# Query/key hi-lo split done straight from PSUM, operands interleaved in one tensor, and attention ticks and DMA queues rearranged

A Trainium2 kernel in raw Bass, reviewed for correctness before it was run.

## The reference

~~~python
import numpy as np
import jax
import jax.numpy as jnp
def _softmax(x, axis=-1):
    return jax.nn.softmax(x, axis=axis)
def _gelu(x):
    return jax.nn.gelu(x, approximate=True)
def _silu(x):
    return jax.nn.silu(x)
def _sigmoid(x):
    return jax.nn.sigmoid(x)
def _layernorm(x, axis=-1, eps=1e-05):
    m = jnp.mean(x, axis=axis, keepdims=True)
    v = jnp.var(x, axis=axis, keepdims=True)
    return (x - m) / jnp.sqrt(v + eps)
def _scatter_add(tgt, idx, src, axis=0):
    return tgt.at[idx].add(src)
def _segment_sum(src, seg, n):
    return jax.ops.segment_sum(src, seg, n)
kernel_name = 'mk_xattn_ffn_d1_seqx_r8_ce7f29'
def setup_inputs(seed: int=0):
    np.random.seed(seed)
    _w = jnp.asarray
    def _rec_inputs():
        import jax
        import jax.numpy as jnp
        _rk = jax.random.key(seed)
        x = 7.22e-05 + 1 * jax.random.normal(jax.random.fold_in(_rk, 1), (8, 256, 128), jnp.float32)
        _lenS = 256 - jax.random.randint(jax.random.fold_in(_rk, 7), (8,), 0, max(1, 256 // 4) + 1, jnp.int32)
        _lenS2 = 256 - jax.random.randint(jax.random.fold_in(_rk, 8), (8,), 0, max(1, 256 // 4) + 1, jnp.int32)
        _ctx_1024P = jax.random.normal(jax.random.fold_in(_rk, 11), (8, 16, 128), jnp.float32)
        _ctx_1024c = jax.random.dirichlet(jax.random.fold_in(_rk, 511), 0.3 * jnp.ones((16,), jnp.float32), (8, 256))
        _ctx_1024t = jnp.einsum('bsk,bkd->bsd', _ctx_1024c, _ctx_1024P)
        _ctx_1024t = _ctx_1024t * jax.lax.rsqrt(jnp.mean(jnp.square(_ctx_1024t)) + 1e-12) * 0.953939
        ctx_1024 = 4.13588e-05 + 0.999923 * (_ctx_1024t + 0.3 * jax.random.normal(jax.random.fold_in(_rk, 611), (8, 256, 128), jnp.float32))
        return (x, ctx_1024)
    x, ctx_1024 = _rec_inputs()
    def _L0_xattn_setup():
        import jax, jax.numpy as jnp
        import numpy as np
        EMBED = 128
        HEADS = 16
        HEAD_DIM = EMBED // HEADS
        key = jax.random.key(seed)
        ks = jax.random.split(key, 11)
        B, S, E = (4, 256, EMBED)
        scale = 1.0 / np.sqrt(E)
        inp = {'Q': jax.random.normal(ks[0], (B, S, E), jnp.float32), 'K': jax.random.normal(ks[1], (B, S, E), jnp.float32), 'V': jax.random.normal(ks[2], (B, S, E), jnp.float32), 'Wq': jax.random.normal(ks[3], (E, E), jnp.float32) * scale, 'Wk': jax.random.normal(ks[4], (E, E), jnp.float32) * scale, 'Wv': jax.random.normal(ks[5], (E, E), jnp.float32) * scale, 'Wo': jax.random.normal(ks[6], (E, E), jnp.float32) * scale, 'bq': jax.random.normal(ks[7], (E,), jnp.float32) * 0.01, 'bk': jax.random.normal(ks[8], (E,), jnp.float32) * 0.01, 'bv': jax.random.normal(ks[9], (E,), jnp.float32) * 0.01, 'bo': jax.random.normal(ks[10], (E,), jnp.float32) * 0.01}
        return inp
    _L0_xattn_all = _L0_xattn_setup()
    _L0_xattn_in = {k: v for k, v in _L0_xattn_all.items() if k in ('Wq', 'Wk', 'Wv', 'Wo', 'bq', 'bk', 'bv', 'bo')}
    del _L0_xattn_all
    def _L0_ffn_setup():
        import jax, jax.numpy as jnp
        import numpy as np
        H_DIM, E_DIM = (128, 64)
        N_SHARED, N_ROUTED, TOP_K = (2, 16, 4)
        B, S = (4, 256)
        key = jax.random.key(seed)
        ks = jax.random.split(key, 6)
        sc = 1.0 / np.sqrt(H_DIM)
        ec = 1.0 / np.sqrt(E_DIM)
        return {'x': jax.random.normal(ks[0], (B, S, H_DIM), dtype=jnp.float32), 'shared_up': jax.random.uniform(ks[1], (N_SHARED, E_DIM, H_DIM), jnp.float32, -sc, sc), 'shared_down': jax.random.uniform(ks[2], (N_SHARED, H_DIM, E_DIM), jnp.float32, -ec, ec), 'routed_up': jax.random.uniform(ks[3], (N_ROUTED, E_DIM, H_DIM), jnp.float32, -sc, sc), 'routed_down': jax.random.uniform(ks[4], (N_ROUTED, H_DIM, E_DIM), jnp.float32, -ec, ec), 'router_w': jax.random.uniform(ks[5], (N_ROUTED, H_DIM), jnp.float32, -sc, sc)}
    _L0_ffn_all = _L0_ffn_setup()
    _L0_ffn_in = {k: v for k, v in _L0_ffn_all.items() if k in ('shared_up', 'shared_down', 'routed_up', 'routed_down', 'router_w')}
    del _L0_ffn_all
    return {'x': x, 'ctx_1024': ctx_1024, 'L0_xattn_Wq': _L0_xattn_in['Wq'], 'L0_xattn_Wk': _L0_xattn_in['Wk'], 'L0_xattn_Wv': _L0_xattn_in['Wv'], 'L0_xattn_Wo': _L0_xattn_in['Wo'], 'L0_xattn_bq': _L0_xattn_in['bq'], 'L0_xattn_bk': _L0_xattn_in['bk'], 'L0_xattn_bv': _L0_xattn_in['bv'], 'L0_xattn_bo': _L0_xattn_in['bo'], 'L0_ffn_shared_up': _L0_ffn_in['shared_up'], 'L0_ffn_shared_down': _L0_ffn_in['shared_down'], 'L0_ffn_routed_up': _L0_ffn_in['routed_up'], 'L0_ffn_routed_down': _L0_ffn_in['routed_down'], 'L0_ffn_router_w': _L0_ffn_in['router_w']}
def reference(x, ctx_1024, L0_xattn_Wq, L0_xattn_Wk, L0_xattn_Wv, L0_xattn_Wo, L0_xattn_bq, L0_xattn_bk, L0_xattn_bv, L0_xattn_bo, L0_ffn_shared_up, L0_ffn_shared_down, L0_ffn_routed_up, L0_ffn_routed_down, L0_ffn_router_w):
    import jax
    import jax.numpy as jnp
    def _L0_xattn_ref(Q, K, V, Wq, Wk, Wv, Wo, bq, bk, bv, bo):
        import jax, jax.numpy as jnp
        import numpy as np
        EMBED = 128
        HEADS = 16
        HEAD_DIM = EMBED // HEADS
        B, S, E = Q.shape
        H, Dh = (HEADS, HEAD_DIM)
        q = (Q @ Wq.T + bq).reshape(B, S, H, Dh).transpose(0, 2, 1, 3)
        k = (K @ Wk.T + bk).reshape(B, S, H, Dh).transpose(0, 2, 1, 3)
        v = (V @ Wv.T + bv).reshape(B, S, H, Dh).transpose(0, 2, 1, 3)
        A = jnp.einsum('bhqd,bhkd->bhqk', q, k) / np.sqrt(Dh).astype(np.float32)
        causal = jnp.tril(jnp.ones((S, S), dtype=bool))
        A = jnp.where(causal, A, -jnp.inf)
        w = jax.nn.softmax(A, axis=-1)
        out = jnp.einsum('bhqk,bhkd->bhqd', w, v)
        out = out.transpose(0, 2, 1, 3).reshape(B, S, E)
        return out @ Wo.T + bo
    def _L0_ffn_ref(x, shared_up, shared_down, routed_up, routed_down, router_w):
        import jax, jax.numpy as jnp
        import numpy as np
        H_DIM, E_DIM = (128, 64)
        N_SHARED, N_ROUTED, TOP_K = (2, 16, 4)
        B, S = (4, 256)
        b, s, h = x.shape
        xt = x.reshape(-1, h)
        up_s = jnp.einsum('th,seh->tse', xt, shared_up)
        shared = jnp.einsum('tse,she->th', jax.nn.gelu(up_s, approximate=False), shared_down)
        probs = jax.nn.softmax(xt @ router_w.T, axis=-1)
        topk_p, topk_i = jax.lax.top_k(probs, TOP_K)
        gate = jnp.zeros_like(probs).at[jnp.arange(xt.shape[0])[:, None], topk_i].add(topk_p)
        up_r = jnp.einsum('th,reh->tre', xt, routed_up)
        act = jax.nn.gelu(up_r, approximate=False) * gate[:, :, None]
        routed = jnp.einsum('tre,rhe->th', act, routed_down)
        return (shared + routed).reshape(b, s, h)
    x = x + _L0_xattn_ref(_layernorm(x, axis=-1), ctx_1024, ctx_1024, L0_xattn_Wq, L0_xattn_Wk, L0_xattn_Wv, L0_xattn_Wo, L0_xattn_bq, L0_xattn_bk, L0_xattn_bv, L0_xattn_bo)
    x = x + _L0_ffn_ref(_layernorm(x, axis=-1), L0_ffn_shared_up, L0_ffn_shared_down, L0_ffn_routed_up, L0_ffn_routed_down, L0_ffn_router_w)
    return x
_drawn_inputs = setup_inputs
def setup_inputs(seed=0):
    import zlib
    import numpy as np
    out = dict(_drawn_inputs(seed))
    spreads = {}
    factors = {'L0_xattn_bq': 23.384, 'L0_xattn_bk': 64.0, 'L0_xattn_bv': 5.672, 'L0_xattn_bo': 5.415}
    for name, (base, spread) in spreads.items():
        noise = np.random.default_rng([zlib.crc32(name.encode()), seed]).standard_normal(out[name].shape)
        drawn = base * np.exp(spread * noise) if base else spread * noise
        out[name] = jnp.asarray(drawn.astype(out[name].dtype))
    for name, factor in factors.items():
        out[name] = (out[name] * factor).astype(out[name].dtype)
    return out
~~~

## The kernel before

This version passed the check below.

Parts that the change does not touch are left out, as marked.

~~~python
from contextlib import ExitStack
import numpy as np
import concourse.bass as bass
from concourse import mybir
F32 = mybir.dt.float32
F32R = mybir.dt.float32r
BF16 = mybir.dt.bfloat16
U32 = mybir.dt.uint32
ALU = mybir.AluOpType
ACT = mybir.ActivationFunctionType
AX = mybir.AxisListType.X
P = 128
BANK = 512
class Turn:
    def __init__(self, at, first, batches):
        self.at, self.first, self.batches = at, first, batches
    def batch(self, lag):
        c = self.at - lag
        return None if isinstance(c, int) and not 0 <= c < self.batches else c
    def side(self, lag):
        return (self.first - lag) % 2
def count(n):
    return max(n, 0) if isinstance(n, int) else n
def xattn_moe_kernel(nc, x, ctx_t, wq_t, wk_t, wv_t, wo_t, bq, bk, bv, bo, sup_t, rup_t, sdown, rdown, router_t,
                     ident, ident_bf, future, spread, expert_no, out):
    NB, S, E = x.shape
    T = NB * S
    H, DH = 16, 8
    QB = S // P
    G, J = 4, 4
    UNITS = 12
    NR, TOPK = router_t.shape[1], 4
    ED = 64
    NCH = (sup_t.shape[1] + rup_t.shape[1]) // P
    NTT = T // P
    NCT = T // BANK
    QROWS, MROWS = 3 * DH, 2
    VW = 32
    LAST_LAG = 4
    FUTURE_COPIES = 4
    x_v = x.rearrange("b (t p) e -> p (b t) e", p=P)
    out_v = out.rearrange("b (t p) e -> p (b t) e", p=P)
    with ExitStack() as stack:
        def sb(name, shape, dt):
            return stack.enter_context(nc.sbuf_tensor("sb_" + name, shape, dt))
        def sem(name):
            return stack.enter_context(nc.semaphore("s_" + name))
        psum = stack.enter_context(nc.psum_tensor("psum", [P, 8, BANK], F32))
        BANK_M, BANK_S, BANK_PV, BANK_A, BANK_B = 0, 2, 4, 6, 7
# ... lines 50 to 58 left out
        rw_sb = sb("rw", [E, NR], F32)
        bq_sb = sb("bq", [P, 1], F32)
        bk_sb = sb("bk", [P, 1], F32)
        bv_sb = sb("bv", [P, P], F32)
        bo_sb = sb("bo", [P, P], F32)
        up_h = sb("up_h", [E, NCH * P], F32R)
        up_l = sb("up_l", [E, NCH * P], F32R)
        dn_h = sb("dn_h", [P, NCH * E], F32R)
        dn_l = sb("dn_l", [P, NCH * E], F32R)
        ones = sb("ones", [P, MROWS * H * S // P], F32)
        x2 = sb("x2", [P, NTT, E], F32)
        xn = sb("xn", [P, NTT, E], F32)
        xn_t = sb("xn_t", [E, T], F32)
        st1 = sb("st1", [P, NTT, 6], F32)
        mv1 = sb("mv1", [P, NTT, 2], F32)
        var1 = sb("var1", [P, NTT], F32)
        rs1 = sb("rs1", [P, NTT], F32)
        halfs = sb("halfs", [P, NTT], F32)
        ctx2 = [sb(f"ctx{s}", [E, S], F32) for s in range(2)]
        qk = sb("qk", [P, 2 * S], F32)
        qk_h = sb("qk_h", [P, 2 * S], F32R)
        qk_l = sb("qk_l", [P, 2 * S], F32R)
        q_op = [sb(f"q_op{s}", [QROWS + MROWS, H, S], F32R) for s in range(2)]
        k_op = [sb(f"k_op{s}", [QROWS + MROWS, H, S], F32R) for s in range(2)]
        v_op = [sb(f"v_op{s}", [P, QB, H, VW], F32) for s in range(2)]
        mx = [sb(f"mx{s}", [P, QB, H], F32) for s in range(2)]
        m_parts = [sb(f"m_parts{h}", [P, QB, MROWS, H // 2], F32R) for h in range(2)]
        m_t = [sb(f"m_t{h}", [MROWS * H // 2, S], F32R) for h in range(2)]
        probs = [sb(f"probs{g}", [P, J * S + J * P], F32) for g in range(G)]
        up_f, dn_f = probs[2][:, 0:NCH * P], probs[3][:, 0:NCH * E]
        o_raw = sb("o_raw", [P, G, S], F32)
        num = sb("num", [P, S], F32)
        den = sb("den", [P, S], F32)
        rden = sb("rden", [P, S], F32)
        att = sb("att", [P, S], F32)
# ... lines 94 to 96 left out
        rs2 = sb("rs2", [P, QB], F32)
        xn2 = sb("xn2", [P, QB, E], F32)
        xn2_t = sb("xn2_t", [E, S], F32)
        xh = sb("xh", [E, T], F32R)
        xl = sb("xl", [E, T], F32R)
        lg = sb("lg", [P, QB, NR], F32)
# ... lines 103 to 115 left out
        NF = 3
# ... lines 117 to 119 left out
        hid_l = [sb(f"hid_l{n}", [P, BANK], F32R) for n in range(NF)]
        y_t = o_raw[:, 0:2, :].rearrange("p g q -> p (g q)")
        y = o_raw[:, 2:4, :].rearrange("p g (a e) -> p (g a) e", e=E)
        x_in = [sem(f"x_in{q}") for q in range(4)]
        w_in, c_in, ff_in = sem("w_in"), sem("c_in"), sem("ff_in")
        ones_set, ones_in, half_set, v_ones_set = sem("ones_set"), sem("ones_in"), sem("half_set"), sem("v_ones_set")
        stats1, rstd1, xn_done, xnt_ps, xnt_read = sem("stats1"), sem("rstd1"), sem("xn_done"), sem("xnt_ps"), sem("xnt_read")
        resid = sem("resid")
        w_hi, w_lo = sem("w_hi"), sem("w_lo")
        ctx_in = sem("ctx_in")
        qk_ps, qk_read = sem("qk_ps"), sem("qk_read")
        qk_hi, qk_lo = sem("qk_hi"), sem("qk_lo")
        op_in = [sem(f"op_in{h}") for h in range(2)]
        v_ps, v_read = sem("v_ps"), sem("v_read")
        m_ps, m_max = sem("m_ps"), sem("m_max")
        m_split, mt_ps, mt_read = sem("m_split"), sem("mt_ps"), sem("mt_read")
        m_in = [sem(f"m_in{h}") for h in range(2)]
        s_ps, s_exp, s_mask = sem("s_ps"), sem("s_exp"), sem("s_mask")
        pv_ps, pv_read = sem("pv_ps"), sem("pv_read")
        num_in, den_in = sem("num_in"), sem("den_in")
        den_inv, att_done, o_ps, x2_done = sem("den_inv"), sem("att_done"), sem("o_ps"), sem("x2_done")
        stats2, rstd2, xn2_done = sem("stats2"), sem("rstd2"), sem("xn2_done")
        xn2t_ps, xn2t_read, xh_done, xl_done = sem("xn2t_ps"), sem("xn2t_read"), sem("xh_done"), sem("xl_done")
        r_ps, r_exp, r_step, g_last = sem("r_ps"), sem("r_exp"), sem("r_step"), sem("g_last")
        gt_ps, gt_read = sem("gt_ps"), sem("gt_read")
        u_ps, gate_ps, u_gelu, hid_done = sem("u_ps"), sem("gate_ps"), sem("u_gelu"), sem("hid_done")
        hid_hi, hid_lo, d_ps, d_read, y_ps, y_done = (sem("hid_hi"), sem("hid_lo"), sem("d_ps"), sem("d_read"),
                                                      sem("y_ps"), sem("y_done"))
        out_done = sem("out_done")
        RSTEPS = 15
        block = stack.enter_context(nc.Block())
        def apart(eng):
            eng.wait_ge(x_in[0], 16)
        def attention(eng, turn_of):
            for i in range(LAST_LAG):
                turn_of(Turn(i, i, NB))
            with eng.Fori(0, (NB - LAST_LAG) // 2) as k:
                for u in range(2):
                    turn_of(Turn(k * 2 + (LAST_LAG + u), LAST_LAG + u, NB))
            for i in range(NB, NB + LAST_LAG):
                turn_of(Turn(i, i, NB))
        users = {
            BANK_A: [("qk", 0, qk_read, 2, 2), ("router", 4, r_step, RSTEPS, 1), ("v", 1, v_read, 1, 1), ("gates", 4, gt_read, 1, 2)],
            BANK_B: [("max1", 2, mt_read, 2, 2), ("xn2", 4, xn2t_read, 1, 1), ("max0", 1, mt_read, 2, 1), ("o", 3, x2_done, 1, 1)],
        }
        def bank_free(turn, bank, step):
            order = users[bank]
            at = [u[0] for u in order].index(step)
            for back in range(1, 3 * len(order)):
                name, lag, reader, per, which = order[(at - back) % len(order)]
                c = Turn(turn.at - (0 if back <= at else 1 + (back - at - 1) // len(order)), 0, NB).batch(lag)
                if c is not None:
                    return reader, count(per * c + which)
            return None
        @block.sync
        def _(sp):
            for q in range(4):
                sp.dma_start(x2[:, 4 * q:4 * q + 4, :], x_v[:, 4 * q:4 * q + 4, :]).then_inc(x_in[q], 16)
                if q == 0:
                    for dst, src in ((wq_sb, wq_t), (wk_sb, wk_t)):
                        sp.dma_start(dst[:, :], src).then_inc(w_in, 16)
                    for dst, src in ((bq_sb, bq), (bk_sb, bk)):
                        sp.dma_start(dst[:, :], src).then_inc(w_in, 16)
            def operands(c, side, half):
                heads = slice(half * H // 2, (half + 1) * H // 2)
                rows = slice(half * P // 2, (half + 1) * P // 2)
                sp.wait_ge(qk_lo, count(c + 1))
                apart(sp)
                sp.wait_ge(s_ps, count(UNITS * (c - 2) + UNITS // 2 * (half + 1)))
                for n, (q_part, k_part) in enumerate(((qk_h, qk_h), (qk_h, qk_l), (qk_l, qk_h))):
                    sp.dma_start(q_op[side][DH * n:DH * n + DH, heads, :].bitcast(F32), q_part[rows, 0:S].bitcast(F32)).then_inc(op_in[half], 16)
                    sp.dma_start(k_op[side][DH * n:DH * n + DH, heads, :].bitcast(F32), k_part[rows, S:2 * S].bitcast(F32)).then_inc(op_in[half], 16)
            def maxima(c, side, half):
                heads = slice(half * H // 2, (half + 1) * H // 2)
                sp.wait_ge(mt_read, count(2 * c + 1 + half))
                sp.dma_start(q_op[side][QROWS:QROWS + MROWS, heads, :].bitcast(F32), m_t[half][:, :].bitcast(F32)).then_inc(m_in[half], 16)
            def turn_of(turn):
                c = turn.batch(0)
                if c is not None:
                    sp.wait_ge(v_ps, count(c - 1))
                    apart(sp)
                    start = c * S
                    sp.dma_start(ctx2[turn.side(0)][:, :], ctx_t[:, bass.ds(start, S)]).then_inc(ctx_in, 16)
                c = turn.batch(1)
                if c is not None:
                    operands(c, turn.side(1), 1)
                c = turn.batch(2)
                if c is not None:
                    maxima(c, turn.side(2), 1)
                c = turn.batch(3)
                if c is not None:
                    sp.wait_ge(pv_read, count(2 * c + 2))
                    sp.wait_ge(att_done, count(c))
                    for j in range(J):
                        sp.dma_start(num[32 * j:32 * j + 32, :], o_raw[32 * j:32 * j + DH, :, :]).then_inc(num_in, 16)
                c = turn.batch(0)
                if c is not None:
                    operands(c, turn.side(0), 0)
                c = turn.batch(1)
                if c is not None:
                    maxima(c, turn.side(1), 0)
            attention(sp, turn_of)
            with sp.Fori(0, NCT) as n:
                sp.wait_ge(y_done, n + 2)
                apart(sp)
                sp.dma_start(out_v[:, bass.ds(n * (BANK // P), BANK // P), :], y).then_inc(out_done, 16)
            sp.wait_ge(out_done, 16 * (NCT + 1))
        @block.gpsimd
        def _(pool):
            nc.gpsimd.memset(halfs[:, :], -0.5).then_inc(half_set, 1)
            nc.gpsimd.memset(ones[:, :], 1.0).then_inc(ones_set, 1)
            pool.wait_ge(ones_set, 1)
            for side in range(2):
                pool.dma_start(k_op[side][QROWS:QROWS + MROWS, :, :].bitcast(F32), ones[:, :]).then_inc(ones_in, 16)
            for side in range(2):
                nc.gpsimd.memset(v_op[side][:, :, :, :], 1.0).then_inc(v_ones_set, 1)
            def rstd_1(q):
                tiles = slice(4 * q, 4 * q + 4)
                pool.wait_ge(stats1, 8 * q + 8)
                nc.gpsimd.tensor_scalar(var1[:, tiles], mv1[:, tiles, 1], 1e-5, None, ALU.add).then_inc(rstd1, 1)
                pool.wait_ge(rstd1, 2 * q + 1)
                nc.gpsimd.tensor_tensor(rs1[:, tiles], var1[:, tiles], halfs[:, tiles], ALU.pow).then_inc(rstd1, 1)
            def lo_part(dst, full, high, n=slice(None)):
                return nc.gpsimd.tensor_tensor(dst[:, n], full[:, n], high[:, n].bitcast(F32), ALU.subtract)
            def select(c, t):
                g, u = divmod(t, 3)
                pool.wait_ge(s_exp, count(UNITS * c + t + 1))
                apart(pool)
                if u < 2:
                    v = probs[g][:, u * BANK:(u + 1) * BANK].rearrange("p (j q) -> p j q", j=2)[:, :, 0:P]
# ... lines 250 to 253 left out
            def turn_of(turn):
                for t in range(UNITS):
                    c = turn.batch(4)
                    if t == 0 and c is not None:
                        pool.wait_ge(stats2, count(4 * c + 4))
                        apart(pool)
                        nc.gpsimd.tensor_scalar(var2[:, :], mv2[:, :, 1], 1e-5, None, ALU.add).then_inc(rstd2, 1)
                        pool.wait_ge(rstd2, count(2 * c + 1))
                        nc.gpsimd.tensor_tensor(rs2[:, :], var2[:, :], halfs[:, 0:QB], ALU.pow).then_inc(rstd2, 1)
                    c = turn.batch(2)
                    if c is not None:
                        select(c, t)
                    c = turn.batch(3)
                    if t == 2 and c is not None:
                        pool.wait_ge(pv_read, count(2 * c + 2))
                        pool.wait_ge(den_inv, count(c))
                        apart(pool)
                        for j in range(J):
                            pool.dma_start(den[32 * j:32 * j + 32, :], o_raw[32 * j + DH:32 * j + 2 * DH, :, :])\
                                .then_inc(den_in, 16)
                    c = turn.batch(0)
                    if t == 3 and c is not None:
                        pool.wait_ge(qk_hi, count(c + 1))
                        for half in range(2):
                            pool.wait_ge(op_in[half], count(96 * c))
                        lo_part(qk_l, qk, qk_h).then_inc(qk_lo, 1)
                    c = turn.batch(4)
                    if t == 6 and c is not None:
                        pool.wait_ge(xh_done, count(c + 1))
                        nc.gpsimd.tensor_tensor(xl[:, bass.ds(c * S, S)], xn2_t[:, :],
                                                xh[:, bass.ds(c * S, S)].bitcast(F32), ALU.subtract).then_inc(xl_done, 1)
                if not isinstance(turn.at, int):
                    return
                if turn.at == 0:
                    for q in range(1, 4):
                        rstd_1(q)
                    pool.wait_ge(xn_done, NTT)
                    pool.wait_ge(c_in, 16 * 9)
                    nc.gpsimd.tensor_tensor(x2[:, :, :], x2[:, :, :],
                                            bo_sb[:, :].unsqueeze(1).to_broadcast([P, NTT, E]), ALU.add).then_inc(resid, 1)
                if turn.at == 1:
                    pool.wait_ge(w_hi, 2)
                    lo_part(up_l, up_f, up_h).then_inc(w_lo, 1)
                    lo_part(dn_l, dn_f, dn_h).then_inc(w_lo, 1)
            pool.wait_ge(half_set, 1)
            rstd_1(0)
            attention(pool, turn_of)
        @block.scalar
        def _(act):
# ... lines 303 to 312 left out
            def read_xn(q):
                act.wait_ge(xnt_ps, q + 1)
                nc.scalar.copy(xn_t[:, BANK * q:BANK * (q + 1)], psum[:, BANK_PV + q % 2, :]).then_inc(xnt_read, 1)
            def read_pv(c, n):
                act.wait_ge(pv_ps, count(G * c + 2 * n + 2))
                act.wait_ge(num_in, count(64 * c))
                act.wait_ge(den_in, count(64 * c))
                nc.scalar.copy(o_raw[:, 2 * n:2 * n + 2, :].rearrange("p g q -> p (g q)"), psum[:, BANK_PV + n, :])\
                    .then_inc(pv_read, 1)
            def read_maxima(c, half):
                act.wait_ge(mt_ps, count(2 * c + 1 + half))
                act.wait_ge(m_in[half], count(16 * c))
                nc.scalar.copy(m_t[half][:, :], psum[0:MROWS * H // 2, BANK_B, 0:S]).then_inc(mt_read, 1)
            def turn_of(turn):
                for t in range(UNITS):
                    c = turn.batch(2)
                    if c is not None:
                        g, u = divmod(t, 3)
                        act.wait_ge(s_ps, count(UNITS * c + t + 1))
                        nc.scalar.activation(probs[g][:, u * BANK:(u + 1) * BANK], psum[:, BANK_S + t % 2, :], ACT.Exp,
                                             scale=float(DH) ** -0.5).then_inc(s_exp, 1)
                    if t == 0 and c is not None:
                        read_maxima(c, 1)
                    c = turn.batch(0)
                    if t == 1 and c is not None:
                        act.wait_ge(qk_ps, count(c + 1))
                        act.wait_ge(qk_lo, count(c))
                        if isinstance(c, int) and c == 0:
                            act.wait_ge(w_in, 64)
                        nc.scalar.activation(qk[:, 0:S], psum[:, BANK_A, 0:S], ACT.Identity, bias=bq_sb[:, :]).then_inc(qk_read, 1)
                        nc.scalar.activation(qk[:, S:2 * S], psum[:, BANK_A, S:2 * S], ACT.Identity, bias=bk_sb[:, :])\
                            .then_inc(qk_read, 1)
                    c = turn.batch(3)
                    if t == 2 and c is not None:
                        read_pv(c, 1)
                    c = turn.batch(4)
                    if t == 3 and c is not None:
                        act.wait_ge(xn2t_ps, count(c + 1))
                        nc.scalar.copy(xn2_t[:, :], psum[:, BANK_B, 0:S]).then_inc(xn2t_read, 1)
                    c = turn.batch(1)
                    if t == 7 and c is not None:
                        read_maxima(c, 0)
                    c = turn.batch(2)
                    if t == 8 and c is not None:
                        read_pv(c, 0)
                    c = turn.batch(4)
                    if t == 8 and c is not None:
                        act.wait_ge(r_step, count(RSTEPS * c + 6))
                        nc.scalar.activation(ex[:, :, :], lgm[:, :, :], ACT.Exp).then_inc(r_exp, 1)
                    if t == 11 and c is not None:
                        act.wait_ge(gt_ps, count(c + 1))
                        nc.scalar.copy(gate_t[:, bass.ds(c * S, S)], psum[0:3 * NR, BANK_A, 0:S // 2].bitcast(BF16))\
                            .then_inc(gt_read, 1)
                if not isinstance(turn.at, int):
                    return
                if turn.at == 0:
                    read_xn(1)
                if turn.at == 1:
                    read_xn(2)
                    read_xn(3)
                    act.wait_ge(ff_in, 16 * 5)
                    nc.scalar.copy(up_h[:, :], up_f).then_inc(w_hi, 1)
                    nc.scalar.copy(dn_h[:, :], dn_f).then_inc(w_hi, 1)
                    act.wait_ge(w_lo, 2)
            read_xn(0)
# ... lines 378 to 383 left out
            def high(n, k):
                at = n * NCH + k
                act.wait_ge(hid_done, at + 1)
                act.wait_ge(d_ps, count(at - NF + 1) if isinstance(at, int) else at - NF + 1)
                nc.scalar.copy(hid_h[k % NF][:, :], hid[k % NF]).then_inc(hid_hi, 1)
            def read_d(n):
                act.wait_ge(d_ps, (n + 1) * NCH)
                act.wait_ge(y_ps, n + 1)
                nc.scalar.copy(y_t, psum[:, 5, :]).then_inc(d_read, 1)
            def tile_of(n, first):
                for k in range(NCH):
# ... lines 395 to 407 left out
        def _(dve):
# ... lines 409 to 416 left out
            def apply_1(q):
                dve.wait_ge(rstd1, 2 * q + 2)
                for a in range(4 * q, 4 * q + 4):
                    nc.vector.tensor_scalar(xn[:, a, :], x2[:, a, :], mv1[:, a, 0:1], rs1[:, a:a + 1],
                                            ALU.subtract, ALU.mult).then_inc(xn_done, 1)
            def split_maxima(c, side, half):
                heads = slice(half * H // 2, (half + 1) * H // 2)
                m = mx[side][:, :, heads]
                high, low = (m_parts[half][:, :, n, :] for n in range(2))
                dve.wait_ge(m_max, count(UNITS * c + UNITS // 2 * (half + 1)))
                dve.wait_ge(mt_ps, count(2 * c - 1 + half))
                nc.vector.tensor_scalar(high, m, -1.0, None, ALU.mult).then_inc(m_split, 1)
                dve.wait_ge(m_split, count(4 * c + 2 * half + 1))
                nc.vector.scalar_tensor_tensor(low, m, -1.0, high.bitcast(F32), ALU.mult, ALU.subtract).then_inc(m_split, 1)
            def choose(c):
                def step(n, ins):
                    ins.then_inc(r_step, 1)
                    return n + 1
                def after(n):
                    dve.wait_ge(r_step, count(RSTEPS * c + n))
                return step, after
            def turn_of(turn):
                for t in range(UNITS):
# ... lines 440 to 451 left out
                            split_maxima(c, turn.side(1), t // 6)
                    c = turn.batch(4)
                    if t == 1 and c is not None:
                        dve.wait_ge(rstd2, count(2 * c + 2))
                        for a in range(QB):
                            nc.vector.tensor_scalar(xn2[:, a, :], x2[:, bass.ds(c * QB + a, 1), :].rearrange("p a e -> p (a e)"),
                                                    mv2[:, a, 0:1], rs2[:, a:a + 1], ALU.subtract, ALU.mult)\
                                .then_inc(xn2_done, 1)
                    c = turn.batch(0)
                    if t == 2 and c is not None:
                        dve.wait_ge(qk_read, count(2 * c + 2))
                        for half in range(2):
                            dve.wait_ge(op_in[half], count(96 * c))
                        nc.vector.tensor_copy(qk_h[:, :], qk[:, :]).then_inc(qk_hi, 1)
                    c = turn.batch(4)
                    if t == 4 and c is not None:
                        dve.wait_ge(xn2t_read, count(c + 1))
                        nc.vector.tensor_copy(xh[:, bass.ds(c * S, S)], xn2_t[:, :]).then_inc(xh_done, 1)
                    if t == 6 and c is not None:
                        step, after = choose(c)
                        dve.wait_ge(r_ps, count(c + 1))
                        n = step(0, nc.vector.tensor_copy(lg[:, :, :].rearrange("p a r -> p (a r)"), psum[:, BANK_A, 0:QB * NR]))
                        after(n)
                        apart(dve)
                        for a in range(QB):
                            n = step(n, nc.vector.max(top[:, a, :], lg[:, a, :]))
                        after(n)
                        apart(dve)
                        for a in range(QB):
                            n = step(n, nc.vector.max_index(top_i[:, a, :], top[:, a, :], lg[:, a, :]))
                        n = step(n, nc.vector.tensor_tensor(lgm[:, :, :], lg[:, :, :],
                                                            top[:, :, 0:1].to_broadcast([P, QB, NR]), ALU.subtract))
                        after(n)
                        n = step(n, nc.vector.tensor_tensor(
                            is_top[:, :, :, :], exno[:, :].unsqueeze(1).unsqueeze(3).to_broadcast([P, QB, NR, TOPK]),
                            top_i[:, :, 0:TOPK].unsqueeze(2).to_broadcast([P, QB, NR, TOPK]), ALU.is_equal))
                        after(n)
                        n = step(n, nc.vector.tensor_reduce(chosen[:, :, :], is_top[:, :, :, :], AX, ALU.add))
                    if t == 9 and c is not None:
                        step, after = choose(c)
# ... lines 492 to 511 left out
                    if t == 8 and c is not None:
                        dve.wait_ge(den_in, count(64 * (c + 1)))
                        nc.vector.reciprocal(rden[:, :], den[:, :]).then_inc(den_inv, 1)
                        dve.wait_ge(den_inv, count(c + 1))
                        dve.wait_ge(num_in, count(64 * (c + 1)))
                        dve.wait_ge(o_ps, count(c))
                        nc.vector.tensor_tensor(att[:, :], num[:, :], rden[:, :], ALU.mult).then_inc(att_done, 1)
                    c = turn.batch(1)
                    if t == 10 and c is not None:
# ... lines 521 to 525 left out
                        nc.vector.tensor_tensor(
                            v_op[turn.side(1)][:, :, :, 0:DH],
                            psum[:, BANK_A, 0:QB * P].rearrange("p (a h d) -> p a h d", a=QB, h=H),
                            bv_sb[:, :].rearrange("p (h d) -> p h d", h=H).unsqueeze(1).to_broadcast([P, QB, H, DH]),
                            ALU.add).then_inc(v_read, 1)
                    c = turn.batch(3)
                    if t == 11 and c is not None:
# ... lines 533 to 535 left out
                        nc.vector.tensor_tensor(rows, psum[:, BANK_B, 0:QB * P].rearrange("p (a e) -> p a e", a=QB), rows,
                                                ALU.add).then_inc(x2_done, 1)
                        dve.wait_ge(x2_done, count(c + 1))
                        dve.wait_ge(rstd2, count(2 * c))
                        apart(dve)
# ... lines 541 to 564 left out
            def low(n, k):
# ... lines 566 to 568 left out
                nc.vector.tensor_tensor(hid_l[k % NF][:, :], hid[k % NF], hid_h[k % NF][:, :].bitcast(F32),
                                        ALU.subtract).then_inc(hid_lo, 1)
            def finish(n):
                dve.wait_ge(y_ps, n + 2)
                dve.wait_ge(out_done, 16 * (n + 1))
                nc.vector.tensor_tensor(y, psum[:, 6, :].rearrange("p (a e) -> p a e", e=E),
                                        x2[:, bass.ds(n * (BANK // P), BANK // P), :], ALU.add).then_inc(y_done, 1)
            def tile_of(n, first):
                for k in range(NCH):
# ... lines 578 to 590 left out
        def _(pe):
# ... lines 592 to 597 left out
                pe.wait_ge(xn_done, 4 * q + 4)
                if q >= 2:
                    pe.wait_ge(xnt_read, q - 1)
                for a in range(4):
                    last = nc.tensor.transpose(psum[:, BANK_PV + q % 2, P * a:P * a + P], xn[:, 4 * q + a, :], id_f[:, :])
                last.then_inc(xnt_ps, 1)
            def max_unit(c, side, t):
                g, u = divmod(t, 3)
                if t % 6 == 0:
                    pe.wait_ge(op_in[t // 6], count(96 * (c + 1)))
                pe.wait_ge(m_max, count(UNITS * c + t - 1))
                bank = psum[:, BANK_M + t % 2, :]
                if u < 2:
                    heads = [J * g + 2 * u, J * g + 2 * u + 1]
                    v = bank.rearrange("p (j k) -> p j k", j=2)
                    mm(v[:, :, P:2 * P], id_b[:, :], fut[:, :].unsqueeze(1).to_broadcast([P, 2, P]), start=True, stop=False,
                       skip_group_check=True)
                    for n, h in enumerate(heads):
                        last = mm(v[:, n, :], q_op[side][0:QROWS, h, P:2 * P], k_op[side][0:QROWS, h, :], start=False,
                                  stop=(n == 1), skip_group_check=True)
                else:
# ... lines 619 to 621 left out
                    for n in range(J):
                        last = mm(v[:, n, :], q_op[side][0:QROWS, J * g + n, 0:P], k_op[side][0:QROWS, J * g + n, 0:P],
                                  start=False, stop=(n == J - 1), skip_group_check=True)
                last.then_inc(m_ps, 1)
            def exp_unit(c, side, t):
# ... lines 627 to 640 left out
                last.then_inc(s_ps, 1)
            def pv(c, side, g):
                pe.wait_ge(s_mask, count(UNITS * c + 3 * g + 3))
                if g == 0:
                    pe.wait_ge(v_read, count(c + 1))
                if g % 2 == 0:
                    pe.wait_ge(pv_read, count(2 * c - 1 + g // 2))
                col = S * (g % 2)
                bank = psum[:, BANK_PV + g // 2, :]
# ... lines 650 to 655 left out
                last.then_inc(pv_ps, 1)
            def transpose_maxima(turn, c, half):
                pe.wait_ge(m_split, count(4 * c + 2 * half + 2))
                wait_bank(turn, BANK_B, f"max{half}")
                apart(pe)
                for a in range(QB):
                    last = nc.tensor.transpose(psum[0:MROWS * H // 2, BANK_B, P * a:P * a + P],
                                               m_parts[half][:, a, :, :].rearrange("p m h -> p (m h)").bitcast(F32), id_f[:, :])
                last.then_inc(mt_ps, 1)
            def turn_of(turn):
                for t in range(UNITS):
                    c = turn.batch(1)
                    if c is not None:
                        max_unit(c, turn.side(1), t)
                    c = turn.batch(2)
                    if c is not None:
                        exp_unit(c, turn.side(2), t)
                        if t in (4, 7, 10):
                            pv(c, turn.side(2), (t - 4) // 3)
                        if t == 0:
                            transpose_maxima(turn, c, 1)
                    c = turn.batch(3)
                    if t == 1 and c is not None:
                        pv(c, turn.side(3), 3)
                    c = turn.batch(0)
                    if t == 1 and c is not None:
                        pe.wait_ge(ctx_in, count(16 * (c + 1)))
                        if isinstance(c, int) and c % 2 == 0:
                            pe.wait_ge(xnt_read, c // 2 + 1)
                        wait_bank(turn, BANK_A, "qk")
                        mm(psum[:, BANK_A, 0:S], wq_sb[:, :], xn_t[:, bass.ds(c * S, S)], start=True, stop=True)
                        mm(psum[:, BANK_A, S:2 * S], wk_sb[:, :], ctx2[turn.side(0)][:, :], start=True, stop=True)\
                            .then_inc(qk_ps, 1)
                    c = turn.batch(4)
                    if t == 3 and c is not None:
                        pe.wait_ge(xn2_done, count(QB * (c + 1)))
                        wait_bank(turn, BANK_B, "xn2")
                        for a in range(QB):
                            last = nc.tensor.transpose(psum[:, BANK_B, P * a:P * a + P], xn2[:, a, :], id_f[:, :])
                        last.then_inc(xn2t_ps, 1)
                    if t == 5 and c is not None:
                        pe.wait_ge(xn2t_read, count(c + 1))
                        wait_bank(turn, BANK_A, "router")
                        for a in range(QB):
                            last = mm(psum[:, BANK_A, NR * a:NR * a + NR], xn2_t[:, P * a:P * a + P], rw_sb[:, :],
                                      start=True, stop=True)
                        last.then_inc(r_ps, 1)
# ... lines 703 to 705 left out
                    if t == 9 and c is not None:
                        wait_bank(turn, BANK_A, "v")
                        for a in range(QB):
                            last = mm(psum[:, BANK_A, P * a:P * a + P], ctx2[turn.side(1)][:, P * a:P * a + P], wv_sb[:, :],
# ... lines 710 to 712 left out
                    if t == 10 and c is not None:
                        pe.wait_ge(att_done, count(c + 1))
                        wait_bank(turn, BANK_B, "o")
                        for a in range(QB):
                            last = mm(psum[:, BANK_B, P * a:P * a + P], att[:, P * a:P * a + P], wo_sb[:, :],
# ... lines 718 to 720 left out
                    if t == 11 and c is not None:
                        pe.wait_ge(g_last, count(c + 1))
                        wait_bank(turn, BANK_A, "gates")
                        apart(pe)
                        bank = psum[:, BANK_A, :].bitcast(BF16)
# ... lines 726 to 747 left out
            pe.wait_ge(xl_done, NB)
            pe.wait_ge(gt_read, NB + 1)
            def up(n, k):
                at = n * NCH + k
# ... lines 752 to 755 left out
                mm(psum[:, k % NF, :], up_h[:, w], xl[:, cols], start=False, stop=False)
                mm(psum[:, k % NF, :], up_l[:, w], xh[:, cols], start=False, stop=True).then_inc(u_ps, 1)
                if k > 0:
                    pe.wait_ge(hid_done, count(at - 1) if isinstance(at, int) else at - 1)
# ... lines 760 to 792 left out
def kernel(x, ctx_1024, L0_xattn_Wq, L0_xattn_Wk, L0_xattn_Wv, L0_xattn_Wo, L0_xattn_bq, L0_xattn_bk, L0_xattn_bv,
# ... lines 794 to 833 left out
    for name, a in arrays.items():
        a = np.ascontiguousarray(a)
        given[f"in_{name}"] = a
        args.append(nc.dram_tensor(f"in_{name}", a.shape, mybir.dt.from_np(a.dtype), kind="ExternalInput").ap())
    args.append(nc.dram_tensor("out_0", (nb, s, e), mybir.dt.float32, kind="ExternalOutput").ap())
# ... lines 839 to 842 left out
~~~

## The change

The change shortens the path from the q/k projection to the matmul operands. ScalarE writes the rounded high parts from PSUM with the bias, and VectorE forms the low parts from the same PSUM bank, so GpSimd drops out of this step. Interleaving q and k in `qk_op` lets each operand DMA carry a q/k pair, so three DMAs per half replace six. The `den` copies move to the sync queue, ScalarE also writes `xh`, and the qk and PV work moves to later ticks to fit the new latencies.

~~~diff
--- before.py
+++ after.py
@@ -36,9 +36,9 @@
     NCT = T // BANK
     QROWS, MROWS = 3 * DH, 2
     VW = 32
     LAST_LAG = 4
-    FUTURE_COPIES = 4
+    QK_TICK = 3
     x_v = x.rearrange("b (t p) e -> p (b t) e", p=P)
     out_v = out.rearrange("b (t p) e -> p (b t) e", p=P)
     with ExitStack() as stack:
         def sb(name, shape, dt):
@@ -64,9 +64,9 @@
         up_h = sb("up_h", [E, NCH * P], F32R)
         up_l = sb("up_l", [E, NCH * P], F32R)
         dn_h = sb("dn_h", [P, NCH * E], F32R)
         dn_l = sb("dn_l", [P, NCH * E], F32R)
-        ones = sb("ones", [P, MROWS * H * S // P], F32)
+        ones = sb("ones", [MROWS * H, S], F32)
         x2 = sb("x2", [P, NTT, E], F32)
         xn = sb("xn", [P, NTT, E], F32)
         xn_t = sb("xn_t", [E, T], F32)
         st1 = sb("st1", [P, NTT, 6], F32)
@@ -74,13 +74,11 @@
         var1 = sb("var1", [P, NTT], F32)
         rs1 = sb("rs1", [P, NTT], F32)
         halfs = sb("halfs", [P, NTT], F32)
         ctx2 = [sb(f"ctx{s}", [E, S], F32) for s in range(2)]
-        qk = sb("qk", [P, 2 * S], F32)
-        qk_h = sb("qk_h", [P, 2 * S], F32R)
-        qk_l = sb("qk_l", [P, 2 * S], F32R)
-        q_op = [sb(f"q_op{s}", [QROWS + MROWS, H, S], F32R) for s in range(2)]
-        k_op = [sb(f"k_op{s}", [QROWS + MROWS, H, S], F32R) for s in range(2)]
+        qk = sb("qk", [P, 4, S], F32R)
+        qk_op = [sb(f"qk_op{s}", [QROWS + MROWS, H, 2, S], F32R) for s in range(2)]
+        q_op, k_op = [o[:, :, 0, :] for o in qk_op], [o[:, :, 1, :] for o in qk_op]
         v_op = [sb(f"v_op{s}", [P, QB, H, VW], F32) for s in range(2)]
         mx = [sb(f"mx{s}", [P, QB, H], F32) for s in range(2)]
         m_parts = [sb(f"m_parts{h}", [P, QB, MROWS, H // 2], F32R) for h in range(2)]
         m_t = [sb(f"m_t{h}", [MROWS * H // 2, S], F32R) for h in range(2)]
@@ -126,10 +124,9 @@
         stats1, rstd1, xn_done, xnt_ps, xnt_read = sem("stats1"), sem("rstd1"), sem("xn_done"), sem("xnt_ps"), sem("xnt_read")
         resid = sem("resid")
         w_hi, w_lo = sem("w_hi"), sem("w_lo")
         ctx_in = sem("ctx_in")
-        qk_ps, qk_read = sem("qk_ps"), sem("qk_read")
-        qk_hi, qk_lo = sem("qk_hi"), sem("qk_lo")
+        qk_ps, qk_hi, qk_lo = sem("qk_ps"), sem("qk_hi"), sem("qk_lo")
         op_in = [sem(f"op_in{h}") for h in range(2)]
         v_ps, v_read = sem("v_ps"), sem("v_read")
         m_ps, m_max = sem("m_ps"), sem("m_max")
         m_split, mt_ps, mt_read = sem("m_split"), sem("mt_ps"), sem("mt_read")
@@ -158,10 +155,10 @@
                     turn_of(Turn(k * 2 + (LAST_LAG + u), LAST_LAG + u, NB))
             for i in range(NB, NB + LAST_LAG):
                 turn_of(Turn(i, i, NB))
         users = {
-            BANK_A: [("qk", 0, qk_read, 2, 2), ("router", 4, r_step, RSTEPS, 1), ("v", 1, v_read, 1, 1), ("gates", 4, gt_read, 1, 2)],
-            BANK_B: [("max1", 2, mt_read, 2, 2), ("xn2", 4, xn2t_read, 1, 1), ("max0", 1, mt_read, 2, 1), ("o", 3, x2_done, 1, 1)],
+            BANK_A: [("qk", 0, qk_lo, 2, 2), ("router", 4, r_step, RSTEPS, 1), ("v", 1, v_read, 1, 1), ("gates", 4, gt_read, 1, 2)],
+            BANK_B: [("max1", 2, mt_read, 2, 2), ("xn2", 4, xh_done, 1, 1), ("max0", 1, mt_read, 2, 1), ("o", 3, x2_done, 1, 1)],
         }
         def bank_free(turn, bank, step):
             order = users[bank]
             at = [u[0] for u in order].index(step)
@@ -182,14 +179,13 @@
                         sp.dma_start(dst[:, :], src).then_inc(w_in, 16)
             def operands(c, side, half):
                 heads = slice(half * H // 2, (half + 1) * H // 2)
                 rows = slice(half * P // 2, (half + 1) * P // 2)
-                sp.wait_ge(qk_lo, count(c + 1))
+                sp.wait_ge(qk_lo, count(2 * c + 2))
                 apart(sp)
                 sp.wait_ge(s_ps, count(UNITS * (c - 2) + UNITS // 2 * (half + 1)))
-                for n, (q_part, k_part) in enumerate(((qk_h, qk_h), (qk_h, qk_l), (qk_l, qk_h))):
-                    sp.dma_start(q_op[side][DH * n:DH * n + DH, heads, :].bitcast(F32), q_part[rows, 0:S].bitcast(F32)).then_inc(op_in[half], 16)
-                    sp.dma_start(k_op[side][DH * n:DH * n + DH, heads, :].bitcast(F32), k_part[rows, S:2 * S].bitcast(F32)).then_inc(op_in[half], 16)
+                for n, pair in enumerate((qk[rows, 0:4:2, :], qk[rows, 0:4:3, :], qk[rows, 1:3, :])):
+                    sp.dma_start(qk_op[side][DH * n:DH * n + DH, heads, :, :].bitcast(F32), pair.bitcast(F32)).then_inc(op_in[half], 16)
             def maxima(c, side, half):
                 heads = slice(half * H // 2, (half + 1) * H // 2)
                 sp.wait_ge(mt_read, count(2 * c + 1 + half))
                 sp.dma_start(q_op[side][QROWS:QROWS + MROWS, heads, :].bitcast(F32), m_t[half][:, :].bitcast(F32)).then_inc(m_in[half], 16)
@@ -208,8 +204,11 @@
                     maxima(c, turn.side(2), 1)
                 c = turn.batch(3)
                 if c is not None:
                     sp.wait_ge(pv_read, count(2 * c + 2))
+                    sp.wait_ge(den_inv, count(c))
+                    for j in range(J):
+                        sp.dma_start(den[32 * j:32 * j + 32, :], o_raw[32 * j + DH:32 * j + 2 * DH, :, :]).then_inc(den_in, 16)
                     sp.wait_ge(att_done, count(c))
                     for j in range(J):
                         sp.dma_start(num[32 * j:32 * j + 32, :], o_raw[32 * j:32 * j + DH, :, :]).then_inc(num_in, 16)
                 c = turn.batch(0)
@@ -262,22 +261,8 @@
                         nc.gpsimd.tensor_tensor(rs2[:, :], var2[:, :], halfs[:, 0:QB], ALU.pow).then_inc(rstd2, 1)
                     c = turn.batch(2)
                     if c is not None:
                         select(c, t)
-                    c = turn.batch(3)
-                    if t == 2 and c is not None:
-                        pool.wait_ge(pv_read, count(2 * c + 2))
-                        pool.wait_ge(den_inv, count(c))
-                        apart(pool)
-                        for j in range(J):
-                            pool.dma_start(den[32 * j:32 * j + 32, :], o_raw[32 * j + DH:32 * j + 2 * DH, :, :])\
-                                .then_inc(den_in, 16)
-                    c = turn.batch(0)
-                    if t == 3 and c is not None:
-                        pool.wait_ge(qk_hi, count(c + 1))
-                        for half in range(2):
-                            pool.wait_ge(op_in[half], count(96 * c))
-                        lo_part(qk_l, qk, qk_h).then_inc(qk_lo, 1)
                     c = turn.batch(4)
                     if t == 6 and c is not None:
                         pool.wait_ge(xh_done, count(c + 1))
                         nc.gpsimd.tensor_tensor(xl[:, bass.ds(c * S, S)], xn2_t[:, :],
@@ -333,28 +318,30 @@
                                              scale=float(DH) ** -0.5).then_inc(s_exp, 1)
                     if t == 0 and c is not None:
                         read_maxima(c, 1)
                     c = turn.batch(0)
-                    if t == 1 and c is not None:
+                    if t == QK_TICK and c is not None:
                         act.wait_ge(qk_ps, count(c + 1))
-                        act.wait_ge(qk_lo, count(c))
+                        for half in range(2):
+                            act.wait_ge(op_in[half], count(48 * c))
                         if isinstance(c, int) and c == 0:
                             act.wait_ge(w_in, 64)
-                        nc.scalar.activation(qk[:, 0:S], psum[:, BANK_A, 0:S], ACT.Identity, bias=bq_sb[:, :]).then_inc(qk_read, 1)
-                        nc.scalar.activation(qk[:, S:2 * S], psum[:, BANK_A, S:2 * S], ACT.Identity, bias=bk_sb[:, :])\
-                            .then_inc(qk_read, 1)
+                        for n, bias in enumerate((bq_sb, bk_sb)):
+                            nc.scalar.activation(qk[:, 2 * n, :], psum[:, BANK_A, S * n:S * n + S], ACT.Identity,
+                                                 bias=bias[:, :]).then_inc(qk_hi, 1)
                     c = turn.batch(3)
-                    if t == 2 and c is not None:
+                    if t == 3 and c is not None:
                         read_pv(c, 1)
                     c = turn.batch(4)
                     if t == 3 and c is not None:
                         act.wait_ge(xn2t_ps, count(c + 1))
                         nc.scalar.copy(xn2_t[:, :], psum[:, BANK_B, 0:S]).then_inc(xn2t_read, 1)
+                        nc.scalar.copy(xh[:, bass.ds(c * S, S)], psum[:, BANK_B, 0:S]).then_inc(xh_done, 1)
                     c = turn.batch(1)
                     if t == 7 and c is not None:
                         read_maxima(c, 0)
                     c = turn.batch(2)
-                    if t == 8 and c is not None:
+                    if t == 9 and c is not None:
                         read_pv(c, 0)
                     c = turn.batch(4)
                     if t == 8 and c is not None:
                         act.wait_ge(r_step, count(RSTEPS * c + 6))
@@ -457,17 +444,14 @@
                             nc.vector.tensor_scalar(xn2[:, a, :], x2[:, bass.ds(c * QB + a, 1), :].rearrange("p a e -> p (a e)"),
                                                     mv2[:, a, 0:1], rs2[:, a:a + 1], ALU.subtract, ALU.mult)\
                                 .then_inc(xn2_done, 1)
                     c = turn.batch(0)
-                    if t == 2 and c is not None:
-                        dve.wait_ge(qk_read, count(2 * c + 2))
-                        for half in range(2):
-                            dve.wait_ge(op_in[half], count(96 * c))
-                        nc.vector.tensor_copy(qk_h[:, :], qk[:, :]).then_inc(qk_hi, 1)
+                    if t == QK_TICK + 1 and c is not None:
+                        for n, bias in enumerate((bq_sb, bk_sb)):
+                            dve.wait_ge(qk_hi, count(2 * c + n + 1))
+                            nc.vector.scalar_tensor_tensor(qk[:, 2 * n + 1, :], psum[:, BANK_A, S * n:S * n + S], bias[:, :],
+                                                           qk[:, 2 * n, :].bitcast(F32), ALU.add, ALU.subtract).then_inc(qk_lo, 1)
                     c = turn.batch(4)
-                    if t == 4 and c is not None:
-                        dve.wait_ge(xn2t_read, count(c + 1))
-                        nc.vector.tensor_copy(xh[:, bass.ds(c * S, S)], xn2_t[:, :]).then_inc(xh_done, 1)
                     if t == 6 and c is not None:
                         step, after = choose(c)
                         dve.wait_ge(r_ps, count(c + 1))
                         n = step(0, nc.vector.tensor_copy(lg[:, :, :].rearrange("p a r -> p (a r)"), psum[:, BANK_A, 0:QB * NR]))
@@ -603,9 +587,9 @@
                 last.then_inc(xnt_ps, 1)
             def max_unit(c, side, t):
                 g, u = divmod(t, 3)
                 if t % 6 == 0:
-                    pe.wait_ge(op_in[t // 6], count(96 * (c + 1)))
+                    pe.wait_ge(op_in[t // 6], count(48 * (c + 1)))
                 pe.wait_ge(m_max, count(UNITS * c + t - 1))
                 bank = psum[:, BANK_M + t % 2, :]
                 if u < 2:
                     heads = [J * g + 2 * u, J * g + 2 * u + 1]
@@ -669,17 +653,17 @@
                         max_unit(c, turn.side(1), t)
                     c = turn.batch(2)
                     if c is not None:
                         exp_unit(c, turn.side(2), t)
-                        if t in (4, 7, 10):
-                            pv(c, turn.side(2), (t - 4) // 3)
+                        if t in (5, 8, 11):
+                            pv(c, turn.side(2), (t - 5) // 3)
                         if t == 0:
                             transpose_maxima(turn, c, 1)
                     c = turn.batch(3)
-                    if t == 1 and c is not None:
+                    if t == 2 and c is not None:
                         pv(c, turn.side(3), 3)
                     c = turn.batch(0)
-                    if t == 1 and c is not None:
+                    if t == QK_TICK and c is not None:
                         pe.wait_ge(ctx_in, count(16 * (c + 1)))
                         if isinstance(c, int) and c % 2 == 0:
                             pe.wait_ge(xnt_read, c // 2 + 1)
                         wait_bank(turn, BANK_A, "qk")
~~~

## The check

The check is the build for the chip, then a run in the instruction-level simulator with its race detector on. The run must end, and the outputs must be finite and agree with the reference within bounds. The ways it can end:

A. it passes
B. a data race: two accesses to the same memory (SBUF, PSUM or DRAM) that nothing orders, a PSUM bank conflict among them
C. a semaphore race: a wait that different increments can meet, or an increment or clear that is not ordered with a wait and can change what the wait sees
D. deadlock or hang: instructions wait on each other for ever, whether the build finds the cycle, the simulator stops, or the run times out
E. NaN or inf turns up in an output or on the way
F. wrong values: finite, but they differ from the reference by more than the check allows
G. a read of memory that was never written or still holds another tile's data, or an access out of bounds
H. the build refuses the kernel: no space, an operand or instruction that the hardware rules do not allow, or a check of the builder such as low-precision accumulation
I. the chip stops the program with an error

## The review, before the run

**BANK_A, two readers (least trust).** ScalarE reads columns 0:S, then S:2S, each `.then_inc(qk_hi, 1)`. VectorE starts its q half after `dve.wait_ge(qk_hi, count(2 * c + n + 1))`, which for n=0 is 2c+1. Nothing orders that read against ScalarE's k read of the same bank and partitions. The Trainium skill's PSUM page counts reads by two engines in one bank and quadrant as a collision on silicon. The columns are disjoint and neither access writes PSUM, so an ordinary race rule has no conflict. Only a bank rule that includes read against read would stop it. Waiting for 2c+2 before both halves would remove the doubt.

**BANK_A reuse.** The router matmul waits for `("qk", 0, qk_lo, 2, 2)`, that is 2c+2. VectorE's second increment follows qk_hi 2c+2, so both engines' reads are finished. Safe.

**`qk` slots.** High parts sit in 0 and 2, low parts in 1 and 3. The slices `0:4:2`, `0:4:3` and `1:3` give (qh,kh), (qh,kl) and (ql,kh), the old three products. ScalarE overwrites only after both `op_in[half]` reach 48c. VectorE inherits that through `qk_hi`. The DMAs wait for `qk_lo` 2c+2. Safe.

**Counts.** `op_in` gains 3×16=48 per half and batch. The PE waits for 48(c+1) and ScalarE for 48c, and the next group cannot be issued before the previous one has landed. `den_in` is still 4×16=64.

**`den` on the sync queue.** `pv_read` 2c+2 covers the o_raw writes and `den_inv` c covers the previous reciprocal. `read_pv` still waits for 64c on both copies before it rewrites o_raw. Safe.

**`xh_done`.** It now comes from ScalarE's second copy, and GpSimd reads `xn2_t` after waiting only for that. The `xn2_t` copy is earlier on the same in-order engine. Safe. BANK_B's reader is now the later of the two copies.

**Deadlock.** In turn c, ScalarE at tick 3 needs op_in[1]≥48c. SP issues `operands(c-1, 1)` earlier in that turn, before its `pv_read` wait, and that issue needs only earlier turns. PE tick 5 (router) needs VectorE tick 4, which needs ScalarE tick 3, which needs PE ticks 2 and 3. `pv(c,3)` at tick 2 precedes `read_pv(c,1)` at tick 3; `pv(.,1)` at 8 precedes `read_pv(.,0)` at 9. No cycle, and the first and last turns also close.

**`probs` reuse.** `pv(c-1,3)` at tick 2 precedes `exp_unit(c,9)` on the PE; groups 0 to 2 finish in the previous turn. Safe.

**Biases on VectorE.** ScalarE waits for `w_in` 64 in batch 0 and VectorE follows through `qk_hi`. Safe.

**DMA shapes.** The destination [8,8,2,256] is contiguous per partition, against a source of [64,2,256]. Walked in order, row d·8+h still maps to (d,h). `ones` became [32,256], matching the now strided [2,16,256] rows. A limit on DMA dimensions, or a miscounted `0:4:3`, would be a build refusal; neither looks likely.

**Space and operands.** `qk` shrinks from 6 KiB to 4 KiB per partition, `ones` grows by 768 bytes, and the operands keep their size. The `scalar_tensor_tensor` has one PSUM tensor input. Every slot and operand row is written before it is read.

**Numerics.** Low = (psum + bias) − high uses the same fp32 sum that was rounded, so high plus low recovers q and k as before.

**Names.** `qk_read`, `qk_h`, `qk_l` and `FUTURE_COPIES` have no remaining visible use.

Chances: A 57%, B 27%, C 2%, D 3%, E 1%, F 2%, G 1%, H 6%, I 1%.

Forecast: A.

## The result

The version failed with a data race.

~~~text
PsumBankConflict: PSUM bank conflict (core 0): DVE READ(psum) and the earlier Activation READ(psum) both use PSUM bank 6, partitions 0-31, and nothing orders them: the earlier instruction is Activation instruction #17 and engine DVE is only synchronized with Activation instructions through #16. Two engines may not access one 2048-byte PSUM bank within the same 32-partition quadrant at the same time, reads included and whether or not their bytes overlap (here partitions 0-127 on Activation and 0-127 on DVE): the bank is one single-ported RAM per partition and the hardware does not arbitrate. On trn2 the NEFF runs to completion and NRT reports TRAINIUM_NC_ERROR_TYPE_PSUM_COLLISION (NRT_EXEC_COMPLETED_WITH_ERR, code 1004), a colliding read can return corrupted data and a colliding Activation or DVE write is mostly dropped; measured for every pairing of a PE write, an Activation read or write and a DVE read or write in one block, clean across quadrants and across banks. Order the two with a semaphore wait, or put them on different banks. (neuron-cc's scheduler fences such pairs, in a pass concourse does not run; Tile serializes the accesses to each PSUM bank.)
Prior Instruction I-737 : ACT Activation out=[dt.float32r@sb_qk_set+512:[[1024, 128], [1, 256]]] in=[dt.float32@psum_set+3328:[[4096, 128], [1, 256]], dt.float32@sb_bk_set:[[1, 128], [1, 1]], 1, 0] func=ActivationFunctionType.Identity  update:S[s_qk_hi]++1
Current Instruction I-1363 : DVE TensorScalarPtr wait:S[s_qk_hi]>=1 out=[dt.float32r@sb_qk_set+256:[[1024, 128], [1, 256]]] in=[dt.float32@psum_set+3072:[[4096, 128], [1, 256]], dt.float32@sb_bq_set:[[1, 128], [1, 1]], dt.float32@sb_qk_set:[[1024, 128], [1, 256]]] op0=AluOpType.add reverse0=False op1=AluOpType.subtract reverse1=False apply_transpose=False is_tensor_scalar_addr=False is_scalar_tensor_tensor=True is_tensor_tensor_scan=False negate_second_output=False  update:S[s_qk_lo]++1
~~~

## The repair

A later version passed the same check. Against the failing version:

~~~diff
--- before.py
+++ after.py
@@ -440,20 +440,20 @@
                     c = turn.batch(4)
                     if t == 1 and c is not None:
                         dve.wait_ge(rstd2, count(2 * c + 2))
                         for a in range(QB):
                             nc.vector.tensor_scalar(xn2[:, a, :], x2[:, bass.ds(c * QB + a, 1), :].rearrange("p a e -> p (a e)"),
                                                     mv2[:, a, 0:1], rs2[:, a:a + 1], ALU.subtract, ALU.mult)\
                                 .then_inc(xn2_done, 1)
                     c = turn.batch(0)
                     if t == QK_TICK + 1 and c is not None:
+                        dve.wait_ge(qk_hi, count(2 * c + 2))
                         for n, bias in enumerate((bq_sb, bk_sb)):
-                            dve.wait_ge(qk_hi, count(2 * c + n + 1))
                             nc.vector.scalar_tensor_tensor(qk[:, 2 * n + 1, :], psum[:, BANK_A, S * n:S * n + S], bias[:, :],
                                                            qk[:, 2 * n, :].bitcast(F32), ALU.add, ALU.subtract).then_inc(qk_lo, 1)
                     c = turn.batch(4)
                     if t == 6 and c is not None:
                         step, after = choose(c)
                         dve.wait_ge(r_ps, count(c + 1))
                         n = step(0, nc.vector.tensor_copy(lg[:, :, :].rearrange("p a r -> p (a r)"), psum[:, BANK_A, 0:QB * NR]))
                         after(n)
                         apart(dve)
~~~

## Why

The fault is in the two new loops that read the q/k projection from PSUM bank 6, `BANK_A`. ScalarE runs `nc.scalar.activation(qk[:, 2 * n, :], psum[:, BANK_A, S * n:S * n + S], ...)` for n = 0 and n = 1, each with `.then_inc(qk_hi, 1)` and no wait between them. VectorE then runs its own loop, with `dve.wait_ge(qk_hi, count(2 * c + n + 1))` inside it and a read of the same bank after each wait.

For batch c = 0 the arithmetic is short. ScalarE's q read raises `qk_hi` to 1 and its k read raises it to 2. VectorE's first step, n = 0, waits for 2·0+0+1 = 1. It may therefore start as soon as the q ACTIVATE is complete, while the k ACTIVATE is reading.

The message shows exactly this pair. The PSUM tensor has 8 × 512 = 4096 words per partition, so bank 6 starts at 3072. The ScalarE instruction reads at 3328 = 3072 + 256, the k half, and writes `sb_qk` at 512, which is slot 2. The VectorE instruction waits for `S[s_qk_hi]>=1`, reads at 3072, the q half, and writes at 256, which is slot 1. Its wait covers ScalarE instructions through #16, the q ACTIVATE, and the k ACTIVATE is #17.

The columns are disjoint and both accesses are reads. The rule the tool applies goes by bank and 32-partition quadrant, "reads included and whether or not their bytes overlap", and both instructions span partitions 0-127.

The same wait value, 2c+1 out of 2 increments per batch, leaves the pair unordered in every batch. The run reports only the one at c = 0. The n = 1 step is sound, because it waits for 2c+2, when both ScalarE reads are done.

The version before had no such pair in this step. VectorE read only SBUF there, in `nc.vector.tensor_copy(qk_h[:, :], qk[:, :])`, after `dve.wait_ge(qk_read, count(2 * c + 2))`. The change gave the projection in that bank a second reader and lowered the first wait by one.

The repair is a single hunk. It adds `dve.wait_ge(qk_hi, count(2 * c + 2))` before the loop and deletes the wait inside it. The value 2c+2 is reached only when both ACTIVATEs of batch c are complete, so no VectorE read of that batch's q/k projection can meet a ScalarE read of it. The next PE write into the bank still waits for `qk_lo` at 2c+2. This is a real ordering and not a way round the check.

Since that hunk is the whole difference and the later version passed, the rest of the change had no part in the failure. That covers the paired operand DMAs, the `den` copies on the sync queue, ScalarE's write of `xh`, the moved ticks and the reshaped `ones`.

Two things stay open. The repair gives up the overlap of VectorE's q half with ScalarE's k read, and what that costs in time is not shown. Placing q and k in different banks, the other way out that the message names, was not run.

## On a chip

It can do harm on a chip, wherever the two reads overlap in time. The Trainium skill's page "PSUM — Partial Sum Buffer" reports ScalarE reads against VectorE reads on one bank and quadrant, disjoint columns included, raising `PSUM_COLLISION` with status 1004 and returning mostly wrong data. Those cases were built so that the two streams overlap; how far these two instructions would overlap was not run.

## The review in hindsight

The review found the cause and ranked it as its least trusted place. It worked out 2c+1 for n = 0, saw that nothing ordered that read against ScalarE's k read, and named the wait for 2c+2 that the repair uses. It then chose another letter, A at 57% against B at 27%.

The step that went wrong is the weight given to "The columns are disjoint and neither access writes PSUM, so an ordinary race rule has no conflict. Only a bank rule that includes read against read would stop it." Both sentences hold, but the forecast leaned towards a detector that tests only overlapping bytes with a write among them, although the check lists a PSUM bank conflict under B. In the sentence just before them the review had stated the rule for the silicon, reads included. A detector that models PSUM banks by that rule must report the pair.

The code gave the answer without a run. Both loops read `psum[:, BANK_A, ...]` over all 128 partitions, and the wait on `qk_hi` before VectorE's first read is one increment short of the last ScalarE read. With an unordered pair worked out and a known rule against it, the place was not closed by any line of code, so passing was not the likelier forecast. The other points marked safe agree with the later pass.

## What to carry to other kernels

When a change makes a second engine read a PSUM bank that another engine already reads, treat the two reads as a conflict, even on disjoint columns. Find the last access by the first engine to that bank and quadrant, and require the second engine's wait to cover that access, directly or through another engine's wait. Check the other direction too: the first engine's next access there has to wait for the second engine's reads. A wait that is split per half of a bank is too early by the halves still being read. Two ways to consider are waiting for the full count and giving each half its own bank.
